# A change to a kernel

A Trainium2 kernel in raw Bass. Each change is traced through the code before it is run; then its result is given, and at the end why.

## The inputs

The reference program's inputs, by name, type and shape:

~~~text
L0_attn_x: float32 [4, 512, 128]
L0_attn_W: float32 [32, 128]
L0_attn_b: float32 [32]
L0_ffn_U1: float32 [128, 32]
L0_ffn_V1: float32 [32, 512]
L0_ffn_b1: float32 [512]
L0_ffn_U2: float32 [512, 32]
L0_ffn_V2: float32 [32, 128]
L0_ffn_b2: float32 [128]
L0_c: float32 [4, 128]
L0_wmod: float32 [128, 768]
L1_attn_Wa: float32 [128, 128]
L1_attn_ba: float32 [128]
L1_attn_Wb: float32 [128, 128]
L1_attn_bb: float32 [128]
L1_attn_Wc: float32 [128, 128]
L1_attn_bc: float32 [128]
L1_ffn_r1_w: float32 [64, 134]
L1_ffn_r1_b: float32 [64]
L1_ffn_r2_w: float32 [32, 64]
L1_ffn_w_up: float32 [32, 512, 128]
L1_ffn_w_down: float32 [32, 128, 256]
L1_ffn_a_up: float32 [16, 256, 128]
L1_ffn_a_down: float32 [16, 128, 128]
L1_c: float32 [4, 128]
L1_wmod: float32 [128, 768]
L2_attn_Wq: float32 [128, 1024]
L2_attn_Wk: float32 [128, 1024]
L2_attn_Wv: float32 [128, 1024]
L2_attn_Wo: float32 [1024, 128]
L2_attn_bo: float32 [128]
L2_ffn_W_r: float32 [128, 128]
L2_ffn_W_k: float32 [128, 128]
L2_ffn_W_v: float32 [128, 128]
L2_ffn_mu_r: float32 [128]
L2_ffn_mu_k: float32 [128]
L2_c: float32 [4, 128]
L2_wmod: float32 [128, 768]
L3_attn_wq: float32 [1024, 128]
L3_attn_wk: float32 [256, 128]
L3_attn_wv: float32 [256, 128]
L3_attn_wo: float32 [128, 1024]
L3_attn_q_norm_w: float32 [64]
L3_attn_k_norm_w: float32 [64]
L3_ffn_wqkv: float32 [2, 128, 1536]
L3_ffn_q_scale: float32 [2, 64]
L3_ffn_k_scale: float32 [2, 64]
L3_ffn_wo: float32 [2, 512, 128]
L3_ffn_ln_g: float32 [2, 128]
L3_ffn_ln_b: float32 [2, 128]
L3_ffn_w1: float32 [2, 128, 682]
L3_ffn_b1: float32 [2, 682]
L3_ffn_w2: float32 [2, 341, 128]
L3_ffn_b2: float32 [2, 128]
L3_c: float32 [4, 128]
L3_wmod: float32 [128, 768]
~~~

## The kernel

This version passes the check below. Parts that the changes do not touch are left out, as marked.

~~~python
from contextlib import ExitStack
import numpy as np
import concourse.bass as bass
from concourse import mybir
F32 = mybir.dt.float32
U32 = mybir.dt.uint32
ALU = mybir.AluOpType
ACT = mybir.ActivationFunctionType
AX_X = mybir.AxisListType.X
C = 128
B = 4
T = 512
# ... lines 13 to 15 left out
TILES = N // 128
TB = T // 128
# ... lines 18 to 32 left out
HID = int(C * 4 * 2 / 3)
VEC = {}
for _name, _n in (("ffn0_b1", 4), ("ffn0_b2", 1), ("scan_ba", 1), ("scan_bb", 1), ("scan_bc", 1),
                  ("r1_b", 1), ("attn2_bo", 1), ("mu_r", 1), ("mu_k", 1), ("qn_w", 1), ("kn_w", 1),
# ... lines 37 to 40 left out
def adaln_blocks(nc, d, out):
    ctx = ExitStack()
    with ctx:
# ... lines 44 to 53 left out
        def sem(name):
            if name not in sems:
                sems[name] = ctx.enter_context(nc.semaphore(name))
            return sems[name]
        pair = ctx.enter_context(nc.psum_tensor("pair", [128, 2, 512], F32))
        bank = [pair[:, i, :] for i in range(2)]
# ... lines 60 to 78 left out
        ln_log = sb("ln_log", [C, 2, T])
# ... lines 80 to 92 left out
        r1_c = sb("r1_c", [C, 64])
        r1_s = sb("r1_s", [6, 64])
        r1_z = sb("r1_z", [C, 64])
# ... lines 96 to 100 left out
        htok = sb("htok", [128, TILES, C])
        ctx.callback(lambda: under[0].close())
        ctx.callback(lambda: scope[0].close())
        def v(name, i=0):
            at, n = VEC[name]
            assert i < n
            return vec[:, at + i:at + i + 1]
# ... lines 108 to 113 left out
        def hb(b):
            return h[:, b, PAD:TP]
        def hh(b, lo, n):
            return h[:, b, PAD + lo:PAD + lo + n]
# ... lines 118 to 138 left out
        def ln_centred(pe, k, b):
            n = 4 * k + b
            src = shifted[:, b, PAD:TP] if k >= 8 else x[:, b, :]
            if k == 0:
                pe.wait_ge(sem(f"rows_loaded{b}"), 16)
            else:
                name, count = x_written(k, b)
                pe.wait_ge(sem(name), count)
            if n >= 3:
                pe.wait_ge(sem("ln_normed"), n if 24 <= n < 28 else n - 1 if n >= 30 else n - 2)
            pe.matmul(ln_bank(n), centre[:, :], src, start=True, stop=True).then_inc(sem("ln_centred"), 1)
        def ln_variance(pe, k, b):
            n = 4 * k + b
            pe.wait_ge(sem("ln_squared"), n + 1)
            if n:
                pe.wait_ge(sem("ln_log"), n)
            pe.matmul(bank[1 if n >= 28 else 3][:, :], mean[:, :], ln_square[:, n % 2, :], start=True, stop=True) \
              .then_inc(sem("ln_variance"), 1)
        def ln_pe(pe, k, before=None, behind_two=None, behind=None):
            def centred(b):
                if before:
                    before(b)
                ln_centred(pe, k, b)
            centred(0)
            for b in range(B):
                if b == 2 and behind_two:
                    behind_two()
                if b + 1 < B:
                    centred(b + 1)
                ln_variance(pe, k, b)
                if behind:
                    behind(b)
        def ln_squared(act, k, b):
            n = 4 * k + b
            act.wait_ge(sem("ln_centred"), n + 1)
            if n >= 2:
                act.wait_ge(sem("ln_variance"), n - 1)
            nc.scalar.activation(ln_square[:, n % 2, :], ln_bank(n), ACT.Square).then_inc(sem("ln_squared"), 1)
        def ln_root(act, k, b):
            n = 4 * k + b
            act.wait_ge(sem("ln_variance"), n + 1)
            if n == 0:
                act.wait_ge(sem("filled"), 1)
            nc.scalar.activation(ln_log[:, n % 2, :], bank[1 if n >= 28 else 3][:, :], ACT.Ln,
                                 bias=eps_col[:, 0:1]).then_inc(sem("ln_log"), 1)
            act.wait_ge(sem("ln_log"), n + 1)
            if n >= 2:
                act.wait_ge(sem("ln_normed"), n - 1)
            nc.scalar.activation(ln_rstd[:, n % 2, :], ln_log[:, n % 2, :], ACT.Exp, scale=-0.5) \
              .then_inc(sem("ln_rstd"), 1)
        def ln_act(act, k, behind=None):
            nc.scalar.preload_act_table_set("natural_log_exp_and_others")
            ln_squared(act, k, 0)
            for b in range(B):
                if b + 1 < B:
                    ln_squared(act, k, b + 1)
                ln_root(act, k, b)
                if behind:
                    behind(b)
        def ln_normed(dve, k, b):
            n = 4 * k + b
            dve.wait_ge(sem("ln_rstd"), n + 1)
            if n >= 2:
                dve.wait_ge(sem("h_ready"), n - 1)
            nc.vector.tensor_tensor(ln_norm[:, n % 2, :], ln_bank(n), ln_rstd[:, n % 2, :],
                                    ALU.mult).then_inc(sem("ln_normed"), 1)
        def ln_dve(dve, k, ahead=None):
            for b in range(B):
                if ahead:
                    ahead(b)
                ln_normed(dve, k, b)
        def ln_scaled(pool, k, b):
# ... lines 211 to 213 left out
            pool.wait_ge(sem("ln_normed"), n + 1)
            dst = conv_h[:, T * b:T * b + T] if k == 0 else mlp_in[b] if k >= 8 else hb(b)
            scale, bias = (scale1(k, b), shift(k, b)) if k < 8 else (v("ln_g", k - 8), v("ln_b", k - 8))
            nc.gpsimd.tensor_scalar(dst, ln_norm[:, n % 2, :], scale, bias, ALU.mult, ALU.add) \
              .then_inc(sem("h_ready"), 1)
        def ln_pool(pool, k):
            for b in range(B):
                ln_scaled(pool, k, b)
# ... lines 222 to 236 stand in the diff
                nc.vector.tensor_copy(into[:, l, :, 0, :], raw[:, l, :, 0, :])
                last = nc.vector.tensor_scalar(into[:, l, :, 1, :], raw[:, l, :, 1, :], 1.0, None, ALU.add)
            last.then_inc(sem("mod_ready"), 1)
            for l in range(hi - lo):
                r = raw[:, l, :, 2, :]
                nc.vector.tensor_scalar(above[:, l, :, :], r, 0.25, None, ALU.max)
                last = nc.vector.tensor_scalar(below[:, l, :, :], r, -0.25, None, ALU.min)
            link(dve, "dve", last)
            for l in range(hi - lo):
                r = raw[:, l, :, 2, :]
                nc.vector.scalar_tensor_tensor(above[:, l, :, :], r, 0.0, above[:, l, :, :], ALU.is_ge, ALU.mult)
                last = nc.vector.scalar_tensor_tensor(below[:, l, :, :], r, 0.0, below[:, l, :, :], ALU.is_lt, ALU.mult)
            link(dve, "dve", last)
            for l in range(hi - lo):
                last = nc.vector.tensor_tensor(into[:, l, :, 2, :], above[:, l, :, :], below[:, l, :, :], ALU.add)
            link(dve, "dve", last)
# ... lines 253 to 256 left out
        conv_mask = tmp_sb("conv_mask", [128, TB, K])
# ... lines 258 to 262 left out
        prob4 = tmp_sb("prob4", [128, 16, 4, K])
        band = tmp_sb("band", [128, TILES, K + 128])
        def htok_pe(pe, into, tokens):
            for i in range(TB):
# ... lines 267 to 273 stand in the diff
                last = pe.matmul(bank[4][half:half + 64, K * (r // 2):K * (r // 2) + K],
                                 conv_h[:, r:N:K], conv_w[:, K - r:2 * K - r], start=True, stop=True)
            last.then_inc(sem("conv_logits"), 1)
            pe.wait_ge(sem("ln_normed"), 4)
            for b in range(B):
                htok_pe(pe, bank[b], lambda i: conv_h[:, T * b + 128 * i:T * b + 128 * i + 128])
            for g in range(4):
                pe.wait_ge(sem("conv_prob"), g + 1)
                for i in range(4):
# ... lines 283 to 290 stand in the diff
                    t, back = TB * b + i, K if i else 0
# ... lines 292 to 297 stand in the diff
                                 source[:, :].rearrange("p (i c) -> p i c", i=TB), ACT.Copy) \
              .then_inc(sem("htok_ready"), 1)
        def conv_act(act):
            act.wait_ge(sem("conv_shifted"), 1)
            nc.scalar.activation(logit[:, :, :], logit[:, :, :], ACT.Exp).then_inc(sem("conv_exp"), 1)
            for b in range(B):
                htok_act(act, b, 0, bank[b])
# ... lines 305 to 308 left out
        def conv_dve(dve):
# ... lines 310 to 320 left out
            for g in range(4):
                rows = slice(4 * g, 4 * g + 4)
                nc.vector.tensor_tensor(prob4[:, rows, :, :], logit[:, rows, :].unsqueeze(2).to_broadcast([128, 4, 4, K]),
                                        row_inv[:, rows].unsqueeze(2).unsqueeze(3).to_broadcast([128, 4, 4, K]),
                                        ALU.mult).then_inc(sem("conv_prob"), 1)
            dve.wait_ge(sem("filled"), 3)
            for g in range(4):
                dve.wait_ge(sem("conv_probT"), g + 1)
                p = bank[4 + g][:, :].rearrange("s (r t q) -> s t q r", r=8, q=TB)
                m = conv_mask[:, :, 8 * g:8 * g + 8].unsqueeze(1).to_broadcast([128, TILES, TB, 8])
                nc.vector.tensor_tensor(band[:, :, K:].rearrange("s t (q r) -> s t q r", r=K)[:, :, :, 8 * g:8 * g + 8],
                                        p, m, ALU.mult).then_inc(sem("conv_band"), 1)
# ... lines 333 to 338 stand in the diff
                                               ALU.mult, ALU.add).then_inc(sem("x_ready"), 1)
        next_block()
        lr_p = tmp_sb("lr_p", [128, B, T])
        lr_h = tmp_sb("lr_h", [128, 2, FB, T])
# ... lines 343 to 346 left out
        def lr_pe(pe):
            def rank(b):
                pe.wait_ge(sem("h_ready"), 4 + b + 1)
                pe.matmul(bank[RANK_BANK[b]][:, :], lr_u1[:, :], hb(b), start=True, stop=True) \
                  .then_inc(sem("lr_p_raw"), 1)
            def up(b):
# ... lines 353 to 355 left out
                for f in range(FB):
                    lo = 32 * f
                    pe.matmul(bank[4 + f][:, :], lr_v1[lo:lo + 32, :], lr_p[lo:lo + 32, b, :],
# ... lines 359 to 378 left out
            pe.wait_ge(sem("ln_normed"), 8)
# ... lines 380 to 386 left out
        def lr_act(act):
            for b in range(B):
                if b >= 2:
                    act.wait_ge(sem("lr_q_raw"), b - 1)
                for f in range(FB):
                    act.wait_ge(sem("up_raw"), FB * b + f + 1)
                    nc.scalar.activation(lr_h[:, b % 2, f, :], bank[4 + f][:, :], ACT.Gelu_apprx_tanh,
                                         bias=v("ffn0_b1", f)).then_inc(sem("up_acted"), 1)
# ... lines 395 to 428 left out
        def scan_pe(pe):
            pe.wait_ge(sem("ln_normed"), 12)
            for b in range(B):
                pe.wait_ge(sem("h_ready"), 8 + b + 1)
                if b >= 2:
                    pe.wait_ge(sem("scan_gates"), 3 * (b - 1))
                for i in range(3):
                    pe.matmul(scan_banks(b)[i][:, :], scan_w[:, i, :], hb(b), start=True, stop=True) \
                      .then_inc(sem("scan_raw"), 1)
        def scan_act(act):
            for b in range(B):
                if b >= 2:
                    act.wait_ge(sem("x_ready"), 8 + b - 1)
                for i, (dst, f, bias) in enumerate(((scan_a, ACT.Sigmoid, "scan_ba"), (scan_b, ACT.Tanh, "scan_bb"),
                                                    (scan_c, ACT.Sigmoid, "scan_bc"))):
                    act.wait_ge(sem("scan_raw"), 3 * b + i + 1)
                    nc.scalar.activation(dst[:, b % 2, :], scan_banks(b)[i][:, :], f, bias=v(bias)) \
# ... lines 446 to 470 left out
        near_zero = tmp_sb("near_zero", [C, B, T])
        statT = tmp_sb("statT", [5, B, T])
        r_hid = tmp_sb("r_hid", [64, B, T])
# ... lines 474 to 522 left out
        y_sum = htok
        early_w = y_tok[:, :, :, :].rearrange("p k t c -> p (k t c)")
        moe_w += [early_w[:, WG * u:WG * u + WG] for u in range(2)]
        htok_dram = nc.dram_tensor("htok_dram", (2 * N + 1, C), F32, kind="Internal").ap()
        y_dram = nc.dram_tensor("y_dram", (2 * N + 1, C), F32, kind="Internal").ap()
# ... lines 528 to 544 stand in the diff
                pe.wait_ge(sem("htok_ready"), B + b + 1)
                for i in range(TB):
                    last = pe.transpose(bank[4 + b][0:5, 128 * i:128 * i + 128], stat[:, TB * b + i, 0:5], ident[:, :])
                last.then_inc(sem("moe_statT_raw"), 1)
            def logits(b):
                pe.wait_ge(sem("moe_hid_ready"), b + 1)
                for i in range(TB):
                    t = TB * b + i
                    last = pe.matmul(bank[4][:, E * t:E * t + E], r_hid[:, b, 128 * i:128 * i + 128], r2_w[:, :],
                                     start=True, stop=True)
# ... lines 555 to 561 stand in the diff
            logits(B - 1).then_inc(sem("moe_logits"), 1)
            pe.wait_ge(sem("routing_dve"), SCORED)
            for g in range(4):
                last = pe.transpose(bank[5][:, 128 * g:128 * g + 128],
                                    score[:, g, :, :].rearrange("p j e -> p (j e)"), ident[:, :])
# ... lines 567 to 626 left out
                if g >= 1:
                    lower(g - 1)
        def moe_out_pe(pe, b):
            pe.wait_ge(sem("y_summed"), b + 1)
# ... lines 631 to 649 stand in the diff
            nc.scalar.preload_act_table(ACT.Silu)
            def turned(g):
                act.wait_ge(sem("xgT_raw"), g + 1)
                nc.scalar.activation(xgT[:, g % 4, :], bank[6 + g % 2][:, 256:256 + 2 * CAP], ACT.Copy) \
                  .then_inc(sem("xgT_ready"), 1)
            turned(0)
            for g in range(G):
                u = g % 2
                if g + 1 < G:
                    turned(g + 1)
                for q in range(3):
                    act.wait_ge(sem("moe_up"), 3 * g + q + 1)
# ... lines 662 to 675 stand in the diff
                last = nc.vector.bn_aggr(mv[:, t, :], bn[:, t, :])
            link(dve, "dve", last)
        def moe_dve(dve):
            def L(ins):
# ... lines 680 to 687 left out
            for b in range(B):
                dve.wait_ge(sem("moe_statT_raw"), b + 1)
                nc.vector.tensor_copy(statT[:, b, :], bank[4 + b][0:5, :]).then_inc(sem("moe_statT_ready"), 1)
# ... lines 691 to 811 left out
        def moe_sums_dve(dve, b):
            dve.wait_ge(sem(f"rows_loaded{b}"), 16 + 32)
            for t in range(TB * b, TB * b + TB):
# ... lines 815 to 817 left out
            for t in range(TB * b, TB * b + TB):
# ... lines 819 to 825 left out
        def moe_sp(sp):
            for name, dst in (("r1_c", r1_c), ("r1_s", r1_s), ("r2_w", r2_w), ("iota_e", iota_e),
                              ("chunk_sum", chunk_sum), ("token_ids", token_ids)):
                sp.dma_start(dst[:, :], d[name]).then_inc(sem("moe_loaded"), 16)
            sp.dma_start(r1_z[:, :], d["r1_s"][5:6, :].to_broadcast([C, 64])).then_inc(sem("moe_loaded"), 16)
# ... lines 831 to 837 left out
            sp.wait_ge(sem("htok_ready"), 2 * B)
            for k in range(2):
                sp.dma_start(rows_of(htok_dram, k, 0, TILES), htok[:, :, :]).then_inc(sem("moe_zeroed"), 16)
# ... lines 841 to 847 left out
                sp.dma_start(moe_w[g % 4][:, :], d["moe_w"][g, :, :]).then_inc(sem(f"moe_w_loaded{g % 4}"), 16)
            for i in range(4):
                sp.wait_ge(sem(f"moe_stored{i}"), 32 * (G // 4))
            for b in range(B):
# ... lines 852 to 860 stand in the diff
                  .then_inc(sem("moe_near"), 1)
        def moe_pool(pool):
            def fetch(g):
                for q in range(2):
# ... lines 865 to 885 left out
        TILE_AT = [64 * t * (t + 1) for t in range(TB)]
# ... lines 887 to 892 left out
        CHUNK_AT = {c: 128 * (4 * f + i) for f, fill in enumerate(FILLS) for i, c in enumerate(fill)}
# ... lines 894 to 896 left out
        v_tok = [tmp_sb(f"v_tok{i}", [128, TB, 128]) for i in range(3)]
# ... lines 898 to 912 left out
        def att_project(pe, u, piece):
            b, p = divmod(u, PAIRS)
            if piece == 0 and p == 0:
                pe.wait_ge(sem("h_ready"), 16 + b + 1)
            if u or piece:
                pe.wait_ge(sem("proj_read"), 3 * u + piece)
            if piece < 2:
                last = pe.matmul(bank[0][:, :], att_w[:, p, piece, :], hb(b), start=True, stop=True)
            else:
                for t in range(TB):
# ... lines 923 to 925 left out
        def att_scores(pe, u, s):
            if s == 0:
                pe.wait_ge(sem("roped"), 4 * u + 4)
                if u == 0:
                    pe.wait_ge(sem("ln_normed"), 20)
# ... lines 931 to 933 left out
            for t, at in STEPS[s]:
                for hd in range(2):
                    lo = 64 * hd
                    last = pe.matmul(score_bank(u, s, hd)[:, at:at + keys(t)],
                                     q_rope[u % 2][lo:lo + 64, 128 * t:128 * t + 128],
                                     k_rope[u % 2][lo:lo + 64, 0:keys(t)], start=True, stop=True)
# ... lines 940 to 951 left out
        def att_values(pe, u, chunks):
# ... lines 953 to 956 left out
            for jc in chunks:
                pe.wait_ge(sem("pt_ready"), 5 * u + (2, 4, 5, 4)[jc])
                for hd in range(2):
                    lo, at = 64 * hd, CHUNK_AT[hd, jc, jc]
                    last = pe.matmul(bank[7][lo:lo + 64, 128 * jc:T], v_tok[u % 3][:, jc, lo:lo + 64],
# ... lines 962 to 968 left out
        def norm4_pe(pe):
            moe_out_pe(pe, 0)
            moe_out_pe(pe, 1)
            ln_centred(pe, 4, 0)
            ln_variance(pe, 4, 0)
            moe_out_pe(pe, 2)
            ln_centred(pe, 4, 1)
            ln_variance(pe, 4, 1)
# ... lines 977 to 979 left out
            ln_centred(pe, 4, 2)
            ln_variance(pe, 4, 2)
            ln_centred(pe, 4, 3)
            att_project(pe, 0, 1)
            ln_variance(pe, 4, 3)
        def att_pe(pe):
            for u in range(-2, UNITS + 1):
# ... lines 987 to 996 left out
                if u == UNITS - 1:
                    pe.wait_ge(sem("s_exp"), 8 * UNITS)
                    ln_variance(pe, 5, 0)
                if u == UNITS:
                    ln_centred(pe, 5, 2)
                if out:
                    att_output(pe, u - 1)
                if u == UNITS - 1:
                    ln_centred(pe, 5, 1)
# ... lines 1006 to 1019 left out
                if u == UNITS - 2:
                    pe.wait_ge(sem("proj_read"), 3 * UNITS)
                    ln_centred(pe, 5, 0)
                if u == UNITS - 1:
                    ln_variance(pe, 5, 1)
            ln_variance(pe, 5, 2)
        def att_exps(act, u, s, hd):
            par = u % 2
            act.wait_ge(sem("s_max"), 8 * u + STEP_END[s] - (0 if hd else len(STEPS[s])))
            for t, at in STEPS[s]:
                n = stat_at(t, hd)
                nc.scalar.activation(soft[par][:, hd, TILE_AT[t]:TILE_AT[t] + keys(t)],
                                     score_bank(u, s, hd)[:, at:at + keys(t)], ACT.Exp, scale=-1.0,
                                     bias=neg_max[:, par, n:n + 1], accum_out=exp_sum[:, par, n:n + 1]) \
                  .then_inc(sem("s_exp"), 1)
        def norm4_act(act):
            nc.scalar.preload_act_table_set("natural_log_exp_and_others")
            for b in range(B):
                ln_squared(act, 4, b)
                ln_root(act, 4, b)
        def att_act(act):
# ... lines 1041 to 1046 left out
            def values(u):
# ... lines 1048 to 1050 left out
                nc.scalar.activation(v_tok[u % 3][:, :, :], bank[0][:, :].rearrange("p (i c) -> p i c", i=TB),
# ... lines 1052 to 1057 left out
            for u in range(-2, UNITS + 1):
# ... lines 1059 to 1085 left out
                if u == UNITS - 2:
                    ln_squared(act, 5, 0)
            for b in range(3):
                ln_root(act, 5, b)
                if b < 2:
                    ln_squared(act, 5, b + 1)
# ... lines 1092 to 1105 left out
        def norm4_dve(dve):
# ... lines 1107 to 1110 left out
            ln_normed(dve, 4, 0)
            moe_add_dve(dve, B - 1)
            ln_normed(dve, 4, 1)
            dve.wait_ge(sem("att_tables"), 32)
            att_rope(dve, 0, 0)
            ln_normed(dve, 4, 2)
            att_rope(dve, 0, 1)
            ln_normed(dve, 4, 3)
        def att_dve(dve):
# ... lines 1120 to 1136 left out
            def add(u):
                b = u // PAIRS
                if u % PAIRS == 0:
                    dve.wait_ge(sem("h_ready"), 16 + b + 1)
# ... lines 1141 to 1147 left out
            for u in range(-2, UNITS + 1):
# ... lines 1149 to 1151 left out
                if u == UNITS:
                    ln_normed(dve, 5, 0)
# ... lines 1154 to 1175 left out
            ln_normed(dve, 5, 1)
            mix_inputs(dve, 0)
            ln_normed(dve, 5, 2)
# ... lines 1179 to 1208 left out
        mix_square = htok[:, 8:16, :].rearrange("p (i t) c -> p i (t c)", i=2)
# ... lines 1210 to 1221 left out
        def mix_gates(act, b):
# ... lines 1223 to 1232 left out
            nc.scalar.activation(below, e, ACT.Ln, bias=one_col[:, 0:1]).then_inc(sem("mix_gated"), 1)
# ... lines 1234 to 1256 left out
        def mix_moves(pool, b):
            pool.wait_ge(sem("h_ready"), 20 + b + 1)
            if b >= 2:
                pool.wait_ge(sem("mix_in"), 2 * b - 2)
            nc.gpsimd.tensor_tensor(mix_move[:, b % 2, :], hb(b), hh(b, -1, T), ALU.subtract) \
# ... lines 1262 to 1296 left out
        def win_scores(pe, W, a, u, key_parts, mask=None):
            if u:
                pe.wait_ge(sem("win_exp"), W.at("win_exp", u))
            if mask is not None:
                for half in range(2):
                    for hd in range(2):
                        lo, to = 64 * hd, 64 * side(hd, half)
                        pe.matmul(bank[2 + half][to:to + 64, :], ident_bf[lo:lo + 64, lo:lo + 64],
                                  mask[lo:lo + 64, 512 * half:512 * half + 512], start=True, stop=True)
            for k in range(4):
                for n in range(len(key_parts(k))):
                    for half in range(2):
                        j = 4 * half + k
                        at, keys = key_parts(j)[n]
                        for hd in range(2):
                            lo, to = 64 * hd, 64 * side(hd, half)
                            src = keys(lo)
                            last = pe.matmul(bank[2 + half][to:to + 64, 128 * k + at:128 * k + at + src.shape[-1]],
                                             a["q"][u % 2][lo:lo + 64, 64 * j:64 * j + 64], src,
                                             start=mask is None, stop=True, skip_group_check=mask is not None)
            last.then_inc(sem("win_s"), 1)
        def win_query_sums(pe, sq):
            for k in range(4):
                for half in range(2):
                    for hd in range(2):
                        lo, to, j = 64 * hd, 64 * side(hd, half), 4 * half + k
                        last = pe.matmul(bank[half][to:to + 64, k:k + 1], sq[lo:lo + 64, 64 * j:64 * j + 64],
                                         head_sum[lo:lo + 64, lo:lo + 1], start=True, stop=True)
# ... lines 1325 to 1333 left out
        def win_values(pe, W, a, u, values_of):
            if u:
                pe.wait_ge(sem("win_pv_read"), W.at("win_pv_read", u))
            for half in range(2):
                pe.wait_ge(sem("win_pt_read"), W.at("win_pt_read", u, half + 1))
                for j in range(4 * half, 4 * half + 4):
                    for hd in range(2):
                        lo, at = 64 * hd, 128 * j + 64 * side(hd, half)
                        last = pe.matmul(bank[4][lo:lo + 64, 64 * j:64 * j + 64], values_of(u, j)[:, lo:lo + 64],
# ... lines 1343 to 1350 left out
        def win_exps(act, W, a, u, half, rq=None):
            act.wait_ge(sem("win_max"), W.at("win_max", u, half + 1))
            for k in range(4):
                j = 4 * half + k
                tile, low = bank[2 + half][:, 128 * k:128 * k + a["keys"]], a["neg_max"][:, u % 2, j:j + 1]
                if rq is None:
                    nc.scalar.activation(a["soft"][u % 2][:, j, :], tile, ACT.Exp, bias=low).then_inc(sem("win_exp"), 1)
                else:
                    nc.scalar.activation(a["soft"][u % 2][:, j, :], tile, ACT.Exp, bias=low, scale=rq[:, u % 2, j:j + 1],
# ... lines 1360 to 1368 left out
        def win_sums(dve, W, a, u, half):
            js = slice(4 * half, 4 * half + 4)
# ... lines 1371 to 1373 left out
        def win_inverse(dve, W, a, u, half):
            js = slice(4 * half, 4 * half + 4)
# ... lines 1376 to 1382 left out
        def win_divide(pool, W, a, u, half):
            js = slice(4 * half, 4 * half + 4)
# ... lines 1385 to 1405 left out
        def kv_key(pe, j):
            b = j // 2
            if j % 2 == 0:
                pe.wait_ge(sem("h_ready"), 24 + b + 1)
            if j >= 2:
                pe.wait_ge(sem("kv_key"), j - 1)
            pe.matmul(bank[(2, 6)[j % 2]][:, :], kv_w[:, 0, 128 * (j % 2):128 * (j % 2) + 128], hb(b),
                      start=True, stop=True).then_inc(sem("kv_raw"), 1)
        def kv_square_sum(pe, j):
            pe.wait_ge(sem("kv_squared"), j + 1)
            pe.wait_ge(sem("ln_log"), min(24 + (j + 1) // 2 + 1, 28))
# ... lines 1417 to 1433 left out
        def kv_root(act, j):
            act.wait_ge(sem("kv_ssq"), j + 1)
            nc.scalar.activation(kv_log[:, j % 2, :], bank[3][:, :], ACT.Ln, bias=rms_eps[:, 0:1],
# ... lines 1437 to 1451 left out
        def mid_pe(pe):
            pe.wait_ge(sem("early_loaded"), 96)
            pe.wait_ge(sem("pt_ready"), 5 * UNITS)
            for s in range(B + 2):
# ... lines 1456 to 1458 left out
                if s == 0:
                    ln_centred(pe, 5, 3)
                if norm:
                    ln_centred(pe, 6, s - 1)
# ... lines 1463 to 1469 left out
                if s == 0:
                    ln_variance(pe, 5, 3)
# ... lines 1472 to 1475 left out
                if norm:
                    if s >= 2:
                        pe.wait_ge(sem("kv_logged"), j + 1)
                    ln_variance(pe, 6, s - 1)
# ... lines 1480 to 1483 left out
        def mid_act(act):
            for s in range(B + 2):
# ... lines 1486 to 1488 left out
                if s == 0:
                    ln_squared(act, 5, 3)
                    ln_root(act, 5, 3)
                if norm:
                    ln_squared(act, 6, s - 1)
# ... lines 1494 to 1499 left out
                if norm:
                    ln_root(act, 6, s - 1)
# ... lines 1502 to 1505 left out
        def mid_dve(dve):
# ... lines 1507 to 1509 left out
            for s in range(B + 2):
# ... lines 1511 to 1514 left out
                if s == 0:
                    ln_normed(dve, 5, 3)
                if s >= 2:
                    kv_scale(dve, 2 * (s - 2))
                if 1 <= s <= B:
                    ln_normed(dve, 6, s - 1)
# ... lines 1521 to 1536 left out
        def alibi_pe(pe):
            pe.wait_ge(sem("ln_normed"), 28)
            pe.wait_ge(sem("x_ready"), 20)
            W, a = W6, A6
            def key_parts(u):
                b, p = divmod(u, PAIRS)
                return lambda j: [(0, lambda lo: kv_k[p % 2][lo:lo + 64, b, 64 * j + 128 - SHORT:64 * j + 128])]
            def project(u):
                if u:
                    pe.wait_ge(sem("win_q"), W.at("win_q", u))
                pe.matmul(bank[5][:, :], alibi_wq[:, u % PAIRS, :], hb(u // PAIRS), start=True, stop=True) \
# ... lines 1548 to 1566 left out
            for s in slots(W):
# ... lines 1568 to 1573 left out
                if left == 2:
                    pe.wait_ge(sem("win_log"), W.after()["win_log"])
                    ln_variance(pe, 7, 0)
                on(W, output, s - 1)
                if left == 2:
                    pe.wait_ge(sem("win_q"), W.after()["win_q"])
                    ln_centred(pe, 7, 1)
                if left == 1:
                    ln_variance(pe, 7, 1)
                on(W, values, s)
                if left == 3:
                    pe.wait_ge(sem("win_log"), W.after()["win_log"])
                    ln_centred(pe, 7, 0)
                if left == 1:
                    ln_centred(pe, 7, 2)
            ln_variance(pe, 7, 2)
            ln_centred(pe, 7, 3)
            ln_variance(pe, 7, 3)
        def alibi_act(act):
# ... lines 1593 to 1604 left out
            def log(u):
# ... lines 1606 to 1608 left out
                nc.scalar.activation(log_qa[:, :, :], pair[:, :, 0:NBLK // 2], ACT.Ln, bias=rms_eps[:, 0:1],
# ... lines 1610 to 1620 left out
            for s in slots(W):
# ... lines 1622 to 1625 left out
                if left == 2:
                    ln_squared(act, 7, 0)
# ... lines 1628 to 1632 left out
                if left == 2:
                    ln_root(act, 7, 0)
                    ln_squared(act, 7, 1)
                if left == 1:
                    ln_root(act, 7, 1)
                    ln_squared(act, 7, 2)
            ln_root(act, 7, 2)
            ln_squared(act, 7, 3)
            ln_root(act, 7, 3)
        def alibi_dve(dve):
            W, a = W6, A6
            def shift_h(b):
                dve.wait_ge(sem("h_ready"), 28 + b + 1)
                shift_dve(dve, b)
            def bias(u, half):
# ... lines 1648 to 1651 left out
                tiles = win_tiles(a, half)
                for k in range(4):
                    j = 4 * half + k
                    last = nc.vector.scalar_tensor_tensor(tiles[:, k, :], tiles[:, k, :], rq_a[:, u % 2, j:j + 1],
# ... lines 1656 to 1673 left out
            for s in slots(W):
                left = W.units - s
                on(W, heads, s - 1)
                if left < 2:
                    ln_normed(dve, 7, 1 - left)
                on(W, bias, s + 1, 0)
                on(W, maxes, s + 1, 0)
                on(W, bias, s + 1, 1)
# ... lines 1682 to 1687 left out
            for b in range(B):
                if b >= 2:
                    ln_normed(dve, 7, b)
# ... lines 1691 to 1697 left out
        def alibi_sp(sp):
            sp.wait_ge(sem("h_ready"), 17)
# ... lines 1700 to 1710 left out
        v_odd = [tmp_sb(f"v_odd{i}", [128, TB, 128]) for i in range(3)]
        v_even = [tmp_sb(f"v_even{i}", [128, TB, 128]) for i in range(3)]
# ... lines 1713 to 1720 left out
        mlp_in = [htok[:, TB * b:TB * b + TB, :].rearrange("p j c -> p (j c)") for b in range(B)]
        qk_tab = rope_tab
        mask_in = htok[:, 0:NBLK, :].rearrange("p j k -> p (j k)")
# ... lines 1724 to 1734 left out
        def local_pe(pe, l):
            W, a = layers[l], A7
            def tokens(b, lo, n):
                return shifted[:, b, PAD + lo:PAD + lo + n]
            def key_parts(u):
                k = win_k[u % 2]
                def parts(j):
                    if j % 2:
                        return [(0, lambda lo: k[lo:lo + 64, 64 * j:64 * j + 128])]
                    return [(0, lambda lo: k[lo:lo + 64, PAD + 64 * j:PAD + 64 * j + 64]),
                            (64, lambda lo: k[lo:lo + 64, 64 * j:64 * j + 64])]
                return parts
            def project(u, piece):
# ... lines 1748 to 1755 left out
                elif piece == 0:
                    pe.wait_ge(sem("ln_normed"), 31)
# ... lines 1758 to 1761 left out
                elif piece == 1:
                    pe.wait_ge(sem("ln_normed"), 32 + 4 * l)
# ... lines 1764 to 1767 left out
                else:
                    for t in range(TB):
# ... lines 1770 to 1805 left out
            for s in slots(W):
# ... lines 1807 to 1814 left out
                if left == 2:
                    pe.wait_ge(sem("win_log"), W.after()["win_log"])
                    ln_variance(pe, k, 0)
                on(W, output, s - 1)
                if left == 2:
                    pe.wait_ge(sem("win_v_read"), W.after()["win_v_read"])
                    ln_centred(pe, k, 1)
                if left == 1:
                    ln_variance(pe, k, 1)
                on(W, project, s + 2, 2)
                on(W, values, s)
                if left == 3:
                    ln_centred(pe, k, 0)
                if left == 1:
                    ln_centred(pe, k, 2)
            ln_variance(pe, k, 2)
        def local_act(act, l):
            W, a, k = layers[l], A7, 8 + l
            if l:
                nc.scalar.preload_act_table_set("natural_log_exp_and_others")
# ... lines 1835 to 1839 left out
            def query_log(u):
# ... lines 1841 to 1843 left out
                nc.scalar.activation(log_q[:, :, :], pair[:, :, 0:NBLK // 2], ACT.Ln, bias=tiny[:, 0:1],
                                     scale=2.0 ** 30).then_inc(sem("win_log"), 1)
            def query_root(u):
# ... lines 1847 to 1849 left out
                nc.scalar.activation(rs_q[:, :], log_q[:, :, :].rearrange("p h k -> p (h k)"), ACT.Exp, scale=-0.5,
                                     bias=ln_clip[:, 0:1]).then_inc(sem("win_rs"), 1)
            def key_log(u):
                act.wait_ge(sem("win_ssq"), W.at("win_ssq", u, 2))
                nc.scalar.activation(a["log"][:, :], bank[1][:, :], ACT.Ln, bias=tiny[:, 0:1], scale=2.0 ** 30) \
                  .then_inc(sem("win_log"), 1)
            def key_root(u):
# ... lines 1857 to 1859 left out
                nc.scalar.activation(a["rs"][:, :], a["log"][:, :], ACT.Exp, scale=-0.5, bias=ln_clip[:, 0:1]) \
                  .then_inc(sem("win_rs"), 1)
            def take_values(u):
# ... lines 1863 to 1865 left out
                tiles = bank[5][:, :].rearrange("p (i c) -> p i c", i=TB)
                nc.scalar.activation(v_odd[u % 3][:, :, :], tiles, ACT.Copy).then_inc(sem("win_v_read"), 1)
# ... lines 1868 to 1873 left out
            for s in slots(W):
# ... lines 1875 to 1879 left out
                if left == 2:
                    ln_squared(act, k, 0)
# ... lines 1882 to 1888 left out
                if left == 2:
                    ln_root(act, k, 0)
                    ln_squared(act, k, 1)
                if left == 1:
                    ln_root(act, k, 1)
                    ln_squared(act, k, 2)
            ln_root(act, k, 2)
            ln_squared(act, k, 3)
            ln_root(act, k, 3)
        def local_dve(dve, l):
# ... lines 1899 to 1923 left out
            def add(u):
                if W.last(u):
                    dve.wait_ge(sem("win_out"), W.at("win_out", u, 1))
                    row = hb(u // LP)
                    nc.vector.tensor_tensor(row, row, bank[6][:, :], ALU.add).then_inc(sem("row_added"), 1)
            def inverse(u, half):
                js = slice(4 * half, 4 * half + 4)
                dve.wait_ge(sem("win_exp"), W.at("win_exp", u, 4 * half + 4))
                nc.vector.reciprocal(a["inv"][:, u % 2, js], a["sum"][:, u % 2, js]).then_inc(sem("win_inv"), 1)
            for s in slots(W):
# ... lines 1934 to 1939 left out
                if left < 2:
                    ln_normed(dve, k, 1 - left)
# ... lines 1942 to 1951 left out
            ln_normed(dve, k, 2)
            ln_normed(dve, k, 3)
# ... lines 1954 to 2000 left out
        def local_sp(sp):
# ... lines 2002 to 2005 left out
            for l in range(2):
                W = layers[l]
                for u in range(W.units):
# ... lines 2009 to 2011 left out
                    sp.dma_start(v_even[u % 3][64:128, 1:, :], v_odd[u % 3][64:128, 0:TB - 1, :]).then_inc(moved, 16)
# ... lines 2013 to 2016 left out
        def mlp_pe(pe, l):
            def up(f):
                b, c = divmod(f, 3)
                n = min(128, HID - 128 * c)
                if c == 0:
                    pe.wait_ge(sem("h_ready"), 4 * (8 + l) + b + 1)
                if f >= 2:
                    pe.wait_ge(sem("mlp_hidden"), 12 * l + f - 1)
                for half in range(2):
                    lo = HID * half + 128 * c
                    last = pe.matmul(up_bank(f, half)[0:n, :], w1[:, l, lo:lo + n], mlp_in[b], start=True, stop=True)
                last.then_inc(sem("up_raw"), 1)
            def down(f):
# ... lines 2030 to 2032 left out
                if c == 0 and b == 0:
                    pe.wait_ge(sem("ln_normed"), 4 * (8 + l) + 3)
# ... lines 2035 to 2040 left out
            ln_centred(pe, 8 + l, 3)
            up(1)
            ln_variance(pe, 8 + l, 3)
# ... lines 2044 to 2048 left out
        def mlp_act(act, l):
            for f in range(12 * l, 12 * l + 12):
# ... lines 2051 to 2055 left out
                nc.scalar.activation(mlp_gelu[f % 2][0:n, :], up_bank(f, 1)[0:n, :], ACT.Gelu,
                                     bias=v("b1g", 3 * l + c)[0:n, :]).then_inc(sem("up_acted"), 1)
        def mlp_dve(dve, l, then):
            def update(b):
                dve.wait_ge(sem("mlp_hid_read"), 12 * l + 3 * b + 3)
                nc.vector.scalar_tensor_tensor(hb(b), down_bank(b)[:, :], v("b2", l), hb(b), ALU.add, ALU.add) \
# ... lines 2062 to 2077 left out
        def final_dve(dve, b):
            nc.vector.scalar_tensor_tensor(x[:, b, :], hb(b), gate(7, b), x[:, b, :], ALU.mult, ALU.add) \
# ... lines 2080 to 2120 left out
        def _(pool):
# ... lines 2122 to 2126 left out
            nc.gpsimd.memset(zeros[:, :], 0.0).then_inc(sem("filled"), 1)
            nc.gpsimd.memset(h[:, :, 0:PAD], 0.0)
            nc.gpsimd.memset(band[:, :, 0:K], 0.0).then_inc(sem("filled"), 1)
            ln_pool(pool, 0)
# ... lines 2131 to 2136 stand in the diff
            att_pool(pool)
            mid_pool(pool)
            alibi_pool(pool)
            ln_pool(pool, 7)
# ... lines 2141 to 2145 left out
        def _(act):
            mod_act(act)
            ln_act(act, 0)
            conv_act(act)
            act.wait_ge(sem("consts"), 64)
            ln_act(act, 1)
# ... lines 2152 to 2158 stand in the diff
            mid_act(act)
            alibi_act(act)
            for l in range(2):
                local_act(act, l)
                mlp_act(act, l)
        @block.vector
        def _(dve):
            def mod_first(b):
                if b == 1:
                    dve.wait_ge(sem("mod_raw"), 1)
# ... lines 2169 to 2184 stand in the diff
            mid_dve(dve)
            dve.wait_ge(sem("kv_loaded"), 64)
            dve.wait_ge(sem("local_loaded"), 64)
            nc.vector.tensor_copy(ident_bf[:, :], ident[:, :]).then_inc(sem("mask_ready"), 1)
# ... lines 2189 to 2197 left out
        def _(pe):
            pe.wait_ge(sem("ln_loaded"), 32)
            def mod_first():
                pe.wait_ge(sem("cond_ready"), 1)
                pe.wait_ge(sem("wmod_loaded"), 16)
                mod_pe(pe, bank[6], range(1))
# ... lines 2204 to 2216 stand in the diff
            mid_pe(pe)
            alibi_pe(pe)
            pe.wait_ge(sem("local_loaded"), 64)
            for l in range(2):
                local_pe(pe, l)
                mlp_pe(pe, l)
def _layouts(a):
# ... lines 2224 to 2238 left out
    put("r1_b", a["L1_ffn_r1_b"])
# ... lines 2240 to 2272 left out
    d["r1_c"], d["r1_s"], d["r2_w"] = r1[:C], r1[C:], a["L1_ffn_r2_w"].T
# ... lines 2274 to 2339 left out
~~~

## The check

Each version is built for the chip and then run in the instruction-level simulator with its race detector on. The run must end, and the outputs must be finite and agree with the reference within bounds. A version can fail by a data race, a semaphore race, a deadlock, NaN or inf, wrong values, a read of memory that it has not written, or a refusal by the build. The simulator fills memory that was never written with NaN and refuses most reads of bytes that still belong to an earlier tile.

## Change 1, to the kernel above

~~~diff
--- before.py
+++ after.py
@@ -222,15 +222,15 @@
         def mod_act(act):
             act.wait_ge(sem("cond_loaded"), 16)
             nc.scalar.activation(cond_silu[:, :], cond[:, :], ACT.Silu).then_inc(sem("cond_ready"), 1)
-        def mod_pe(pe, bank_at, layers_):
+        def mod_pe(pe, bank_at, layers_, first=0):
             for l in layers_:
                 for j in range(6):
-                    at = (6 * l + j) * B
+                    at = (6 * (l - first) + j) * B
                     last = pe.matmul(bank_at[:, at:at + B], wmod[:, l, j * C:(j + 1) * C],
                                      cond_silu[:, B * l:B * l + B], start=True, stop=True)
             last.then_inc(sem("mod_raw"), 1)
         def mod_dve(dve, bank_at, lo, hi):
-            raw = bank_at[:, 24 * lo:24 * hi].rearrange("p (l i j b) -> p l i j b", i=2, j=3, b=B)
+            raw = bank_at[:, 0:24 * (hi - lo)].rearrange("p (l i j b) -> p l i j b", i=2, j=3, b=B)
             into = mod[:, lo:hi, :, :].rearrange("p l (i j) b -> p l i j b", j=3)
             above, below = gate_above[:, lo:hi, :, :], gate_below[:, lo:hi, :, :]
             for l in range(hi - lo):
@@ -267,7 +267,7 @@
                 last = pe.transpose(into[:, 128 * i:128 * i + 128], tokens(i), ident[:, :])
             last.then_inc(sem("htok_raw"), 1)
         def conv_pe(pe):
-            mod_pe(pe, bank[7], range(1, 4))
+            mod_pe(pe, bank[7], range(1, 3), first=1)
             pe.wait_ge(sem("h_ready"), 4)
             for r in range(K):
                 half = 64 * (r % 2)
@@ -283,8 +283,10 @@
                     last = pe.transpose(bank[4 + g][:, 128 * i:128 * i + 128],
                                         prob4[:, 4 * g + i, :, :].rearrange("p a b -> p (a b)"), ident[:, :])
                 last.then_inc(sem("conv_probT"), 1)
+            pe.wait_ge(sem("htok_ready"), 1)
+            mod_pe(pe, bank[0], range(3, 4), first=3)
             pe.wait_ge(sem("conv_band"), 8)
-            for b in range(B):
+            def taken(b):
                 pe.wait_ge(sem("htok_ready"), b + 1)
                 pe.wait_ge(sem("pv_zeroed"), b + 1)
                 for i in range(TB):
@@ -292,6 +294,18 @@
                     last = pe.matmul(bank[4 + b][:, 128 * i - back:128 * i + 128], htok[:, t, :],
                                      band[:, t, K - back:], start=False, stop=(i == TB - 1), skip_group_check=True)
                 last.then_inc(sem("pv_raw"), 1)
+            taken(0)
+            taken(1)
+            ln_centred(pe, 1, 0)
+            taken(2)
+            ln_centred(pe, 1, 1)
+            taken(3)
+            ln_variance(pe, 1, 0)
+            ln_centred(pe, 1, 2)
+            ln_variance(pe, 1, 1)
+            ln_centred(pe, 1, 3)
+            ln_variance(pe, 1, 2)
+            ln_variance(pe, 1, 3)
         def htok_act(act, b, base, source):
             act.wait_ge(sem("htok_raw"), base + b + 1)
             nc.scalar.activation(htok[:, TB * b:TB * b + TB, :],
@@ -333,6 +347,8 @@
                 m = conv_edge[:, 8 * g:8 * g + 8].unsqueeze(1).to_broadcast([K, TILES - 1, 8])
                 nc.vector.tensor_tensor(band[0:K, 1:, 8 * g:8 * g + 8], p[0:K, 0:TILES - 1, TB - 1, :], m, ALU.mult) \
                   .then_inc(sem("conv_band"), 1)
+            dve.wait_ge(sem("mod_raw"), 3)
+            mod_dve(dve, bank[0], 3, 4)
             for b in range(B):
                 dve.wait_ge(sem("pv_raw"), b + 1)
                 nc.vector.scalar_tensor_tensor(x[:, b, :], bank[4 + b][:, :], gate(0, b), x[:, b, :],
@@ -528,17 +544,35 @@
         def rows_of(dram, k, t, n):
             at = 1 + k * N + 128 * t
             return dram[at:at + 128 * n, :].rearrange("(t p) c -> p t c", p=128)
+        HID_BANK = [1, 2, 3, 0]
         def moe_tokens_pe(pe, b):
             pe.wait_ge(sem("h_ready"), 12 + b + 1)
             htok_pe(pe, bank[4 + b], lambda i: hh(b, 128 * i, 128))
+        def moe_hidden_pe(pe, b):
+            if b == 2:
+                pe.wait_ge(sem("ln_log"), 16)
+            else:
+                pe.wait_ge(sem("ln_normed"), {0: 14, 1: 15, 3: 16}[b])
+            pe.matmul(bank[HID_BANK[b]][0:64, :], r1_c[:, :], hb(b), start=True, stop=False)
+        def norm3_pe(pe):
+            ln_centred(pe, 3, 0)
+            ln_centred(pe, 3, 1)
+            ln_variance(pe, 3, 0)
+            ln_centred(pe, 3, 2)
+            ln_variance(pe, 3, 1)
+            ln_centred(pe, 3, 3)
+            ln_variance(pe, 3, 2)
+            moe_tokens_pe(pe, 0)
+            pe.wait_ge(sem("moe_loaded"), 112)
+            moe_hidden_pe(pe, 0)
+            ln_variance(pe, 3, 3)
+            for b in range(1, B):
+                moe_tokens_pe(pe, b)
+                moe_hidden_pe(pe, b)
         def moe_pe(pe):
-            pe.wait_ge(sem("moe_loaded"), 112)
-            pe.wait_ge(sem("ln_normed"), 16)
-            for b in range(B):
-                pe.matmul(bank[b][0:64, :], r1_c[:, :], hb(b), start=True, stop=False)
             for b in range(B):
                 pe.wait_ge(sem("moe_near"), b + 2)
-                pe.matmul(bank[b][0:64, :], r1_z[:, :], near_zero[:, b, :], start=False, stop=False)
+                pe.matmul(bank[HID_BANK[b]][0:64, :], r1_z[:, :], near_zero[:, b, :], start=False, stop=False)
             pe.wait_ge(sem("moe_stats"), 1)
             pe.wait_ge(sem("moe_acted_on"), 2)
             for b in range(B):
@@ -555,7 +589,7 @@
                 return last
             for b in range(B):
                 pe.wait_ge(sem("moe_statT_ready"), b + 1)
-                pe.matmul(bank[b][0:64, :], r1_s[0:5, :], statT[:, b, :], start=False, stop=True) \
+                pe.matmul(bank[HID_BANK[b]][0:64, :], r1_s[0:5, :], statT[:, b, :], start=False, stop=True) \
                   .then_inc(sem("moe_hid_raw"), 1)
                 if b:
                     logits(b - 1)
@@ -631,19 +665,32 @@
             for i in range(TB):
                 last = pe.transpose(bank[4 + b][:, 128 * i:128 * i + 128], y_sum[:, TB * b + i, :], ident[:, :])
             last.then_inc(sem("moe_out"), 1)
-        def moe_tokens_act(act, b):
-            htok_act(act, b, B, bank[4 + b])
+        def moe_magnitude_act(act, b):
+            act.wait_ge(sem("h_ready"), 12 + b + 1)
             nc.scalar.activation(near_zero[:, b, :], hb(b), ACT.Abs).then_inc(sem("moe_magnitude"), 1)
+        def norm3_act(act):
+            nc.scalar.preload_act_table_set("natural_log_exp_and_others")
+            ln_squared(act, 3, 0)
+            ln_squared(act, 3, 1)
+            ln_root(act, 3, 0)
+            ln_squared(act, 3, 2)
+            ln_root(act, 3, 1)
+            ln_squared(act, 3, 3)
+            ln_root(act, 3, 2)
+            htok_act(act, 0, B, bank[4])
+            ln_root(act, 3, 3)
+            moe_magnitude_act(act, 0)
+            for b in range(1, B):
+                htok_act(act, b, B, bank[4 + b])
+                moe_magnitude_act(act, b)
         def moe_act_engine(act):
             nc.scalar.preload_act_table(ACT.Sqrt)
-            for b in range(2, B):
-                moe_tokens_act(act, b)
             act.wait_ge(sem("moe_moments"), 2)
             nc.scalar.activation(stat[:, :, 1], stat[:, :, 1], ACT.Sqrt).then_inc(sem("moe_acted_on"), 1)
             nc.scalar.activation(stat[:, :, 4], stat[:, :, 4], ACT.Sqrt).then_inc(sem("moe_acted_on"), 1)
             for b in range(B):
                 act.wait_ge(sem("moe_hid_raw"), b + 1)
-                nc.scalar.activation(r_hid[:, b, :], bank[b][0:64, :], ACT.Gelu, bias=v("r1_b")[0:64, :]) \
+                nc.scalar.activation(r_hid[:, b, :], bank[HID_BANK[b]][0:64, :], ACT.Gelu, bias=v("r1_b")[0:64, :]) \
                   .then_inc(sem("moe_hid_ready"), 1)
             act.wait_ge(sem("moe_shifted"), 1)
             nc.scalar.activation(prob[:, :, :], prob[:, :, :], ACT.Exp).then_inc(sem("moe_acted_on"), 1)
@@ -662,14 +709,17 @@
                     src = up(u, q, 0) if q < 2 else bank[4 + u][:, 0:2 * CAP].rearrange("p (j c) -> p j c", j=2)
                     nc.scalar.activation(moe_silu[u][:, q, :].rearrange("p (j c) -> p j c", j=2), src, ACT.Silu) \
                       .then_inc(sem("moe_silued"), 1)
-        def moe_stats_dve(dve, b):
+        def moe_bins_dve(dve, b):
             tiles = slice(TB * b, TB * b + TB)
-            rows = htok[:, tiles, :]
-            dve.wait_ge(sem("htok_ready"), B + b + 1)
+            rows = bank[4 + b][:, :].rearrange("p (i c) -> p i c", i=TB)
+            dve.wait_ge(sem("htok_raw"), B + b + 1)
             for i in range(TB):
                 last = nc.vector.bn_stats(bn[:, TB * b + i, :], rows[:, i, :])
             last.then_inc(sem("moe_binned"), 1)
             nc.vector.tensor_reduce(stat[:, tiles, 2], rows, AX_X, ALU.min)
+        def moe_stats_dve(dve, b):
+            tiles = slice(TB * b, TB * b + TB)
+            rows = bank[4 + b][:, :].rearrange("p (i c) -> p i c", i=TB)
             nc.vector.tensor_reduce(stat[:, tiles, 3], rows, AX_X, ALU.max)
             dve.wait_ge(sem("moe_binned"), b + 1)
             for t in range(TB * b, TB * b + TB):
@@ -852,9 +902,10 @@
                 for k in range(2):
                     sp.dma_start(y_tok[:, k, TB * b:TB * b + TB, :], rows_of(y_dram, k, TB * b, TB)) \
                       .then_inc(sem(f"rows_loaded{b}"), 16)
-        def moe_near_pool(pool):
+        def moe_spread_pool(pool):
             pool.wait_ge(sem("moe_loaded"), 112)
             nc.gpsimd.tensor_scalar(r1_z[:, :], r1_z[:, :], 1.0 / C, None, ALU.mult).then_inc(sem("moe_near"), 1)
+        def moe_near_pool(pool):
             for b in range(B):
                 pool.wait_ge(sem("moe_magnitude"), b + 1)
                 nc.gpsimd.tensor_scalar(near_zero[:, b, :], near_zero[:, b, :], 1e-6, None, ALU.is_lt) \
@@ -2131,6 +2182,7 @@
             ln_pool(pool, 1)
             ln_pool(pool, 2)
             scan_pool(pool)
+            moe_spread_pool(pool)
             ln_pool(pool, 3)
             moe_near_pool(pool)
             moe_pool(pool)
@@ -2152,7 +2204,7 @@
             lr_act(act)
             ln_act(act, 2)
             scan_act(act)
-            ln_act(act, 3, behind=lambda b: moe_tokens_act(act, b - 1) if b in (1, 2) else None)
+            norm3_act(act)
             moe_act_engine(act)
             norm4_act(act)
             att_act(act)
@@ -2169,16 +2221,22 @@
                     mod_dve(dve, bank[6], 0, 1)
             ln_dve(dve, 0, ahead=mod_first)
             dve.wait_ge(sem("mod_raw"), 2)
-            mod_dve(dve, bank[7], 1, 4)
+            mod_dve(dve, bank[7], 1, 3)
             conv_dve(dve)
             dve.wait_ge(sem("consts"), 64)
             ln_dve(dve, 1)
             lr_dve(dve)
             ln_dve(dve, 2)
             scan_dve(dve)
-            ln_dve(dve, 3, ahead=lambda b: moe_stats_dve(dve, b - 2) if b >= 2 else None)
-            moe_stats_dve(dve, 2)
-            moe_stats_dve(dve, 3)
+            ln_normed(dve, 3, 0)
+            ln_normed(dve, 3, 1)
+            moe_bins_dve(dve, 0)
+            ln_normed(dve, 3, 2)
+            moe_stats_dve(dve, 0)
+            ln_normed(dve, 3, 3)
+            for b in range(1, B):
+                moe_bins_dve(dve, b)
+                moe_stats_dve(dve, b)
             moe_dve(dve)
             norm4_dve(dve)
             att_dve(dve)
@@ -2204,13 +2262,11 @@
             ln_pe(pe, 0, behind_two=mod_first)
             pe.wait_ge(sem("consts"), 64)
             conv_pe(pe)
-            ln_pe(pe, 1)
             lr_pe(pe)
             ln_pe(pe, 2)
             scan_pe(pe)
             pe.wait_ge(sem("scan_gates"), 9)
-            ln_pe(pe, 3, behind=lambda b: moe_tokens_pe(pe, b - 1) if b else None)
-            moe_tokens_pe(pe, 3)
+            norm3_pe(pe)
             moe_pe(pe)
             norm4_pe(pe)
             att_pe(pe)
~~~

### Trace

1. Hunks in order.
- `mod_pe`/`mod_dve`: columns are now relative to `first` and `lo`.
- `conv_pe`: layers 1 and 2 go to `bank[7]`, layer 3 to `bank[0]` after `htok_ready` 1. The value matmuls become `taken(b)`, interleaved with norm 1.
- `conv_dve`: waits `mod_raw` 3, then reads `bank[0]`.
- MoE on PE: `HID_BANK = [1, 2, 3, 0]`, `moe_hidden_pe`, `norm3_pe`. `moe_pe` loses its waits on `moe_loaded` and `ln_normed` 16.
- ACT: `moe_magnitude_act` and `norm3_act`.
- DVE: `moe_bins_dve` and `moe_stats_dve` read `bank[4 + b]` instead of `htok`.
- Pool: the `r1_z` scaling moves ahead of `ln_pool(pool, 3)`.
- The engine bodies are changed to match.

2. Modulation columns. For layers 1 and 2, `at = (6 * (l - first) + j) * B` runs from 0 to 44 in steps of 4, so columns 0..47 are written. DVE reads `0:24 * 2`, which is 48 columns. Layer 3 writes 0..23 and DVE reads 24. The initial call has `first=0`, `lo=0`, `hi=1`, as before. The shapes agree.

3. Can layer 3 meet other users of bank 0? PE waits `htok_ready` 1, so the ACT copy of bank 0 has ended. `mod_raw` counts 1 (initial), 2 (bank 7), 3 (bank 0), all from PE in order, and DVE waits for 3. PE needs no DVE result between `conv_probT` and that increment, so the wait can be met. The next bank 0 writer depends on `ln_bank`, whose body is left out. The waits on `n - 2` fit a rotation over banks 0, 1, 2, which gives n=6 to bank 0. `ln_centred(pe, 1, 2)` waits for x of batch 2, written by DVE after `mod_dve` and its `link` waits. That closes the reuse.

4. Does someone read layer 3 of `mod` too early? A layer holds two norms, so layer 3 serves k=6 and 7. Those come after many `ln_normed` handoffs from DVE, issued after `mod_dve`. The waits in `ln_scaled` at 211 to 213 are left out, but the DVE chain covers k=6. Layers 1 and 2 are still written by the second call.

5. Norm 1 inside `conv_pe`. `ln_centred(pe, 1, 0)` is n=4 in bank 1. `taken(1)` has already waited `htok_ready` 2, so bank 1 was copied out. Its x wait needs `pv_raw` 1, already issued by `taken(0)`. n=5 in bank 2 follows `htok_ready` 3. `ln_variance(pe, 1, 0)` in bank 3 follows `htok_ready` 4 in `taken(3)`. For n=6, `ln_normed` 4 is norm 0's total. For n=7, `ln_normed` 5 needs DVE to leave `conv_dve`, which needs `pv_raw` 4, issued before. ACT runs square 4, square 5, root 4, square 6, root 5, square 7, and each finds its PE partner in the same order. No cycle.

6. Do the interleaved `start=True` matmuls disturb open accumulations? The `start=False` groups are in banks 4..7, while n=4 and n=5 write banks 1 and 2. The Trainium skill's PSUM page limits the clear to the written bank and quadrants. Those sums stay intact.

7. Norm 3 counts. PE order is c12, c13, v12, c14, v13, c15, v14, tokens 0, hidden 0, v15. c14 wants `ln_normed` 12 and c15 wants 13. Tokens 0 wants `h_ready` 13, which follows DVE's first norm. Hidden 0 wants `ln_normed` 14; DVE issues both first norms before `moe_bins_dve(dve, 0)`, so it arrives. DVE's bins wait `htok_raw` 5, released by tokens 0 without any later DVE work. v15 wants squares 16 and logs 15; ACT issues square 15 and root 14 before it blocks on `htok_raw` 5. ACT's root 15 wants `ln_normed` 14. DVE n=14 and n=15 want `h_ready` 13 and 14. No cycle.

8. Hidden groups. Bank 1 is free after n=13 (14), bank 2 after n=14 (15), bank 3 after `ln_log` 16, and bank 0 after n=15 (16). Each is opened with `start=True`, and the two later pieces and the GELU use the same `HID_BANK[b]`. Norm centring and variance are finished in each bank before its opening, so no start clears a partial sum.

9. `moe_loaded` has six loads plus one broadcast, 7 * 16 = 112. `moe_sp` starts those loads without a printed wait. What SP runs before them is left out, so whether Pool's earlier wait could close a loop is not visible; no printed line makes one. `moe_near` still counts 1 for `r1_z` and `b + 2` for each batch.

10. Who reads bank `4 + b` after the token transposes? PE signals `last.then_inc(sem("htok_raw"), 1)`. ACT does `act.wait_ge(sem("htok_raw"), base + b + 1)` with base 4, then copies the whole of `bank[4 + b]`. DVE now does `dve.wait_ge(sem("htok_raw"), B + b + 1)` and runs `bn_stats` and the minimum on the same bank, all 128 partitions. For b=0 both wait for 5; for b=3 both wait for 8. Before the change DVE waited `htok_ready` and read SBUF.

11. Is there an indirect order? For b=0, ACT enters `htok_act` after root 14, while DVE has finished only n=13 before its bins. Neither `htok_ready` 5 nor `moe_binned` is awaited by the other engine before its read. For b=1, PE issues tokens 1 after v15; ACT may be past `moe_magnitude_act(act, 0)` and DVE past n=15, so both stand ready at the same increment. For b=2 and 3 the same shape repeats. A 512-column ACT copy and four `bn_stats` would naturally overlap.

12. Does read against read matter? The Trainium skill's PSUM page says ScalarE and VectorE reads in one bank and quadrant at once raise `PSUM_COLLISION`, that colliding readers mostly get wrong data, and that hardware does not arbitrate. All four quadrants are shared here. Nothing separates the accesses. The bytes themselves are not in a write conflict, so a detector that looks only at writers would be silent; the check as named includes bank conflicts only if they are modelled for readers.

13. Is bank `4 + b` overwritten while DVE reads? The statistics transposes wait `moe_stats` 1 and `htok_ready`. The `moe_stats` line is left out, but its data need all reductions. No writer conflict is seen. `bn_stats` and `tensor_reduce` each take one PSUM input into SBUF, which is legal.

14. Weighing. The scheduling, counts, bank reuse and modulation columns all hold on the printed lines. The one fault is the unordered ACT and DVE reading of `bank[4]` to `bank[7]`, released by the same `htok_raw` increment, first at b=0. The forecast is a PSUM bank conflict between the token copy and `moe_bins_dve`; the remaining doubt is whether two readers are reported.

Verdict before the run: it fails with a data race (chance of passing: 42 in 100).

### Result

The version failed with a data race.

~~~text
PsumBankConflict: PSUM bank conflict (core 0): Activation READ(bank4) and the earlier DVE READ(bank4) both use PSUM bank 4, partitions 0-31, and nothing orders them: the earlier instruction is DVE instruction #101 and engine Activation is only synchronized with DVE instructions through #95.
Prior Instruction I-5693 : DVE TensorReduce out=[dt.float32@stat_set+2:[[96, 128], [6, 4]]] in=[dt.float32@bank4_set:[[512, 128], [128, 4], [1, 128]]] op=AluOpType.min axis=AxisListType.X 
Current Instruction I-1865 : ACT Activation wait:S[htok_raw]>=5 out=[dt.float32@htok_set:[[2048, 128], [1, 512]]] in=[dt.float32@bank4_set:[[512, 128], [1, 512]], 0, 1, 0] func=ActivationFunctionType.Copy  update:S[htok_ready]++1
~~~

## Trying a fix

Step 10 found this: at bank 4, Activation's `htok_act` copy (`htok_raw` >= 5) meets DVE #101, the minimum `TensorReduce`, while Activation knows DVE only through #95. Waiting `htok_ready` in `moe_bins_dve` orders the copy first for all four banks and covers the later maximum too.

~~~diff
--- before.py
+++ after.py
@@ -713,5 +713,5 @@
             tiles = slice(TB * b, TB * b + TB)
             rows = bank[4 + b][:, :].rearrange("p (i c) -> p i c", i=TB)
-            dve.wait_ge(sem("htok_raw"), B + b + 1)
+            dve.wait_ge(sem("htok_ready"), B + b + 1)
             for i in range(TB):
                 last = nc.vector.bn_stats(bn[:, TB * b + i, :], rows[:, i, :])
~~~

`htok_ready` counts copies, so 5 to 8 place every DVE read of banks 4 to 7 after its copy and, through it, the transposes. The new risk is a loop: copy 0 follows root 14, which needs `ln_normed` 13, while DVE has issued 14; copy 1 needs root 15 and again 14. No loop shows. Later overwrites of the banks rest on `moe_stats`, whose increment is left out, so some doubt remains. Chance of passing: 87 in 100.

The patched version passed the check.

The run confirms that one wait orders the copy before the reads of both helpers, and that no loop arises in the simulator; the patched version was not run on a chip. This cures the fault and keeps the direct PSUM reads. It gives up the overlap of the bins with the copy of the same bank. The `moe_stats` increment is left out, so the later overwrites rest on the passing run.

## Why change 1 failed

The deciding rule is on the Trainium skill's PSUM page: two engines on one bank and quadrant must be ordered, reads against reads included. Before the change DVE waited for `htok_ready` and read `htok` in SBUF, so the token copy had no DVE reader beside it in its bank.

On a chip, overlapping reads raise `PSUM_COLLISION` and mostly return wrong data, by that page, so harm is possible there; this version was not run on one.

The trace in hindsight. The forecast of a failure was right. Steps 10 to 12 decided it, and they hold.

The result settles the doubt of steps 12 and 14, "whether two readers are reported": they are, as a `PsumBankConflict`. The patched version, which differs from the failing one only in one wait, also supports the closures of steps 2 to 9 under the simulator.

Step 3 inferred the bank rotation and what `x_written` waits for from left-out bodies. Step 4 leaned on lines left out in `ln_scaled`, step 9 on the unseen work of SP, and step 13 on the unseen `moe_stats` increment.

To carry over. When a VectorE read is moved from an SBUF copy back to the PSUM bank that ScalarE is copying, check for an order between the two reads themselves. A shared wait on the PE producer gives none, and two reads by different engines in one bank and quadrant still conflict when nothing orders them.
